# A change to a kernel

A Trainium2 kernel in raw Bass. Each change is traced through the code before it is run; then its result is given, and at the end why.

## The inputs

From the reference program:

~~~python
kernel_name = 'mk_adj_resnorm_d2_adj_r2_10c3be'
~~~

The reference program's inputs, by name, type and shape:

~~~text
x: float32 [128, 64, 384]
adj: float32 [128, 64, 64]
L0_gnn_Wq: float32 [384, 384]
L0_gnn_bq: float32 [384]
L0_gnn_Wk: float32 [384, 384]
L0_gnn_bk: float32 [384]
L0_gnn_Wv: float32 [384, 384]
L0_gnn_bv: float32 [384]
L0_gnn_beta: float32 []
L1_gnn_Wl: float32 [2, 384, 384]
L1_gnn_bl: float32 [2, 384]
L1_gnn_Ws: float32 [2, 384, 384]
L1_gnn_bs: float32 [2, 384]
L1_gnn_Wr: float32 [2, 384, 384]
L1_gnn_br: float32 [2, 384]
L1_gnn_ln_w: float32 [2, 384]
L1_gnn_ln_b: float32 [2, 384]
~~~

## The kernel

This version passes the check below.

~~~python
from contextlib import ExitStack
import concourse.bass as bass
from concourse import mybir
F32 = mybir.dt.float32
F32R = mybir.dt.float32r
ALU = mybir.AluOpType
ACT = mybir.ActivationFunctionType
ENG = mybir.EngineType
AX_X = mybir.AxisListType.X
B, N, D, H = 128, 64, 384, 12
HD = D // H
P = 128
KC = D // P
GRAPHS = P // N
T = 2
TOK = T * P
UNITS = B * N // TOK
ROWG = P // HD
HC = H // ROWG
PAIRS = H // 2
VW = HD + 1
NW = 9
BANK = 512
STAGES_BEFORE, STAGES_AFTER = 2, 1
LOOP_FROM, LOOP_TO = 4, 28
NEG = 9000000000000000.0
SCALE_ATT = float(HD) ** -0.5
SCALE_DI = float(D) ** -0.5
EPS_OUTER, EPS_INNER, EPS_SUM = 1e-5, 1e-12, 1e-10
EARLY, MID, LATE, FINAL = 2, 1, 0, -1
LEFT, RIGHT, SELF = 0, 1, 2
class Step:
    def __init__(self, it, par):
        self.it, self.par, self.fixed = it, par, isinstance(it, int)
    def has(self, stage):
        return not self.fixed or 0 <= 2 * self.it + self.par + stage < UNITS
    def unit(self, stage):
        return self.it * 2 + (self.par + stage)
    def slot(self, stage):
        return (self.par + stage) % 2
    def count(self, stage, per, k):
        const = (self.par + stage) * per + k
        if self.fixed:
            value = 2 * self.it * per + const
            return value if value > 0 else None
        assert LOOP_FROM * per + const > 0
        return self.it * (2 * per) + const
    def dma_count(self, stage):
        const = (self.par + stage) // 2 + 1
        if self.fixed:
            value = 16 * (self.it + const)
            return value if value > 0 else None
        assert LOOP_FROM // 2 + const > 0
        return self.it * 16 + 16 * const
def need(eng, sem, value):
    if value is not None:
        eng.wait_ge(sem, value)
def steps(nc, engine, emit):
    for s in range(-STAGES_BEFORE, LOOP_FROM):
        emit(Step(s // 2, s % 2))
    with nc.Fori(LOOP_FROM // 2, LOOP_TO // 2, engines=(engine,), hint_back_edge=True) as it:
        emit(Step(it, 0))
        emit(Step(it, 1))
    for s in range(LOOP_TO, UNITS + STAGES_AFTER):
        emit(Step(s // 2, s % 2))
def resnorm_kernel(nc, x, xT, adj, w, bq, bk, bv, beta, bl, bs, br, ln_w, ln_b, out):
    ctx = ExitStack()
    with ctx:
        def sb(name, shape, dt=F32):
            return ctx.enter_context(nc.sbuf_tensor(name, shape, dt))
        def sem(name):
            return ctx.enter_context(nc.semaphore(name))
        w_hi = sb("w_hi", [P, NW, KC, D], F32R)
        w_lo = sb("w_lo", [P, NW, KC, D], F32R)
        rows = sb("rows", [P, 11, D])
        bq_col = sb("bq_col", [P, KC])
        bk_col = sb("bk_col", [P, KC])
        beta_col = sb("beta_col", [P, 1])
        ident = sb("ident", [P, P])
        mask_lr = sb("mask_lr", [P, 2, P])
        diag_sel = sb("diag_sel", [P, N])
        bv_row = rows[:, 0, :]
        lay_row = [[rows[:, 1 + 5 * l + m, :] for m in range(5)] for l in range(2)]
        G_ROW, BETA_ROW = 3, 4
        x_in = sb("x_in", [P, 2, T, D])
        xT_in = sb("xT_in", [P, 2, KC, TOK])
        adj_in = sb("adj_in", [P, 2, T, N])
        adj_late = sb("adj_late", [P, 2, T, N])
        xT_hi = sb("xT_hi", [P, KC, TOK], F32R)
        xT_lo = sb("xT_lo", [P, KC, TOK], F32R)
        qT = sb("qT", [P, KC, TOK])
        kT = sb("kT", [P, KC, TOK])
        v_stage = sb("v_stage", [P, T, H, VW])
        v_halves = sb("v_halves", [P, T, GRAPHS, H * VW])
        adj_beta = sb("adj_beta", [P, T, N])
        score_add = sb("score_add", [P, T, N])
        probs = sb("probs", [P, T, HC, 2, 2, N])
        row_max = sb("row_max", [P, T * H])
        pT = sb("pT", [P, T * PAIRS, P])
        r_sum = sb("r_sum", [P, T, H])
        h0 = sb("h0", [P, 2, T, D])
        hT = sb("hT", [P, T, KC, P])
        hT_hi = sb("hT_hi", [P, T, KC, P], F32R)
        hT_lo = sb("hT_lo", [P, T, KC, P], F32R)
        u_max = sb("u_max", [P, T])
        u_bias = sb("u_bias", [P, T])
        e_di = sb("e_di", [P, T, N])
        z_di = sb("z_di", [P, T])
        delta = sb("delta", [P, T, 2, N])
        delta_sum = sb("delta_sum", [P, T])
        diag_junk = sb("diag_junk", [P, T, N])
        diag = sb("diag", [P, T])
        den = sb("den", [P, T])
        r_den = sb("r_den", [P, T])
        r_diag = sb("r_diag", [P, T])
        hlr_hi = sb("hlr_hi", [P, T, 2, D], F32R)
        hlr_lo = sb("hlr_lo", [P, T, 2, D], F32R)
        aT = sb("aT", [P, T, 2, P])
        aT_hi = sb("aT_hi", [P, T, 2, P], F32R)
        aT_lo = sb("aT_lo", [P, T, 2, P], F32R)
        late = sb("late", [P, 14 * D])
        hlr = late[:, 0:4 * D].rearrange("p (t m d) -> p t m d", t=T, m=2)
        h_self = late[:, 4 * D:6 * D].rearrange("p (t d) -> p t d", t=T)
        c = late[:, 6 * D:8 * D].rearrange("p (t d) -> p t d", t=T)
        h1 = late[:, 8 * D:10 * D].rearrange("p (t d) -> p t d", t=T)
        y_out = late[:, 10 * D:14 * D].rearrange("p (s t d) -> p s t d", s=2, t=T)
        RAW = 14 // KC
        w_raw = [late[:, r * KC * D:(r + 1) * KC * D].rearrange("p (k d) -> p k d", k=KC)
                 for r in range(RAW)]
        ln0_six, ln0_mv, ln0_rstd = sb("ln0_six", [P, T, 6]), sb("ln0_mv", [P, T, 2]), sb("ln0_rstd", [P, T])
        ln1_six, ln1_mv, ln1_rstd = sb("ln1_six", [P, T, 6]), sb("ln1_mv", [P, T, 2]), sb("ln1_rstd", [P, T])
        ln2_six, ln2_mv, ln2_rstd = sb("ln2_six", [P, T, 6]), sb("ln2_mv", [P, T, 2]), sb("ln2_rstd", [P, T])
        ln0_var, ln1_var, ln2_var = sb("ln0_var", [P, T]), sb("ln1_var", [P, T]), sb("ln2_var", [P, T])
        minus_half = sb("minus_half", [P, T])
        bank = [ctx.enter_context(nc.psum_tensor(f"bank{i}", [P, BANK], F32)) for i in range(8)]
        S_BANKS = bank[0:4]
        PT_BANKS = bank[0:3]
        O_BANKS = [bank[3], bank[0]]
        QK_BANKS = bank[1:4]
        V_BANKS = [bank[0], bank[1]]
        HT_BANKS = [bank[4], bank[5]]
        U_BANK = bank[6]
        HLR_BANKS = [bank[7], bank[4], bank[5], bank[6]]
        AT_BANK = bank[7]
        SELF_BANKS = [bank[4], bank[5]]
        CTX_BANKS = [bank[6], bank[7]]
        consts_in, cols_in = sem("consts_in"), sem("cols_in")
        raw_in = [sem(f"raw_in{r}") for r in range(RAW)]
        w_hi_set, w_lo_set = sem("w_hi_set"), sem("w_lo_set")
        bq_scaled = sem("bq_scaled")
        mask_steps, consts_set, v_cleared = sem("mask_steps"), sem("consts_set"), sem("v_cleared")
        x_loaded = [sem(f"x_loaded{i}") for i in range(2)]
        xT_loaded = [sem(f"xT_loaded{i}") for i in range(2)]
        adj_loaded = [sem(f"adj_loaded{i}") for i in range(2)]
        xhi_ready, xlo_ready = sem("xhi_ready"), sem("xlo_ready")
        qk_psum, qk_ready = sem("qk_psum"), sem("qk_ready")
        v_psum, v_staged, v_moved = sem("v_psum"), sem("v_staged"), sem("v_moved")
        adj_kept, adj_scaled = sem("adj_kept"), sem("adj_scaled")
        neg_ready, add_ready = sem("neg_ready"), sem("add_ready")
        s_psum, s_masked, max_ready = sem("s_psum"), sem("s_masked"), sem("max_ready")
        s_shifted, p_ready = sem("s_shifted"), sem("p_ready")
        pT_psum, pT_ready = sem("pT_psum"), sem("pT_ready")
        o_psum, r_sum_ready, o_scaled = sem("o_psum"), sem("r_sum_ready"), sem("o_scaled")
        x_added = sem("x_added")
        ln0_stats, ln0_aggr, h0_ready = (sem(n) for n in ("ln0_stats", "ln0_aggr", "h0_ready"))
        ln0_eps, ln0_rs = sem("ln0_eps"), sem("ln0_rs")
        hT_psum = sem("hT_psum")
        hT_ready, hThi_ready, hTlo_ready = sem("hT_ready"), sem("hThi_ready"), sem("hTlo_ready")
        u_psum, u_max_ready, u_bias_ready = sem("u_psum"), sem("u_max_ready"), sem("u_bias_ready")
        e_ready, delta_ready, diag_ready = sem("e_ready"), sem("delta_ready"), sem("diag_ready")
        den_ready, r_den_ready, r_diag_ready = sem("den_ready"), sem("r_den_ready"), sem("r_diag_ready")
        hlr_psum, hlr_ready, hlrhi_ready, hlrlo_ready = (
            sem(n) for n in ("hlr_psum", "hlr_ready", "hlrhi_ready", "hlrlo_ready"))
        aT_psum, aT_masked, aThi_ready, aTlo_ready = (
            sem(n) for n in ("aT_psum", "aT_masked", "aThi_ready", "aTlo_ready"))
        self_psum, self_ready, self_scaled = sem("self_psum"), sem("self_ready"), sem("self_scaled")
        ctx_psum, ctx_ready = sem("ctx_psum"), sem("ctx_ready")
        ln1_stats, ln1_aggr, ln1_g, ln1_done = (
            sem(n) for n in ("ln1_stats", "ln1_aggr", "ln1_g", "ln1_done"))
        ln1_eps, ln1_rs = sem("ln1_eps"), sem("ln1_rs")
        h1_ready = sem("h1_ready")
        sum_ready = sem("sum_ready")
        ln2_stats, ln2_aggr, y_ready = (sem(n) for n in ("ln2_stats", "ln2_aggr", "y_ready"))
        ln2_eps, ln2_rs = sem("ln2_eps"), sem("ln2_rs")
        y_stored = [sem(f"y_stored{i}") for i in range(2)]
        def need_alone(eng, st, sem, value):
            if not st.fixed:
                eng.wait_ge(consts_set, 1)
            need(eng, sem, value)
        block = ctx.enter_context(nc.Block())
        @block.sync
        def _(sp):
            def load_xT(st, ahead):
                need_alone(sp, st, xlo_ready, st.count(ahead - 2, 1, 1))
                slot = st.slot(ahead)
                sp.dma_start(xT_in[:, slot], xT[st.unit(ahead)]).then_inc(xT_loaded[slot], 16)
            def load_x(st, ahead):
                slot = st.slot(ahead)
                need_alone(sp, st, x_added, st.count(ahead - 2, 2, 2))
                sp.dma_start(x_in[:, slot], x[st.unit(ahead)]).then_inc(x_loaded[slot], 16)
                sp.dma_start(adj_in[:, slot], adj[st.unit(ahead)]).then_inc(adj_loaded[slot], 16)
            def raw_weight(n):
                if n >= RAW:
                    sp.wait_ge(w_hi_set, n - RAW + 1)
                    sp.wait_ge(w_lo_set, n - RAW + 1)
                sp.dma_start(w_raw[n % RAW], w[n]).then_inc(raw_in[n % RAW], 16)
            sp.dma_start(xT_in[:, 0], xT[0]).then_inc(xT_loaded[0], 16)
            sp.dma_start(w_raw[0], w[0]).then_inc(raw_in[0], 16)
            sp.dma_start(bq_col[:, :], bq).then_inc(cols_in, 16)
            sp.dma_start(bk_col[:, :], bk).then_inc(cols_in, 16)
            sp.dma_start(beta_col[:, :], beta.partition_broadcast(P)).then_inc(cols_in, 16)
            for n in range(1, RAW):
                raw_weight(n)
            for at, vector in enumerate([bv] + [v[l] for l in range(2) for v in (bl, br, bs, ln_w, ln_b)]):
                sp.dma_start(rows[:, at, :], vector.partition_broadcast(P)).then_inc(consts_in, 16)
            for n in range(RAW, NW):
                raw_weight(n)
            def step(st):
                if st.has(EARLY + 1):
                    load_xT(st, EARLY + 1)
                if st.has(MID + 1):
                    load_x(st, MID + 1)
                if st.has(FINAL):
                    need_alone(sp, st, y_ready, st.count(FINAL, 2, 2))
                    slot = st.slot(FINAL)
                    sp.dma_start(out[st.unit(FINAL)], y_out[:, slot]).then_inc(y_stored[slot], 16)
                if st.has(EARLY):
                    need_alone(sp, st, v_staged, st.count(EARLY, 2, 2))
                    if st.fixed and st.unit(EARLY) == 0:
                        sp.wait_ge(v_cleared, 2)
                    for g in range(GRAPHS):
                        for half in range(2):
                            src = v_stage[g * N:(g + 1) * N, :, half * PAIRS:(half + 1) * PAIRS, :]
                            dst = v_halves[half * N:(half + 1) * N, :, g, half * PAIRS * VW:(half + 1) * PAIRS * VW]
                            sp.dma_start(dst, src.rearrange("p t h d -> p t (h d)")).then_inc(v_moved, 16)
            steps(nc, ENG.SP, step)
            for slot in range(2):
                sp.wait_ge(y_stored[slot], 16 * UNITS // 2)
        @block.tensor
        def _(pe):
            def product(o, pairs):
                last = len(pairs) - 1
                for n, ((l_hi, l_lo), (r_hi, r_lo)) in enumerate(pairs):
                    nc.tensor.matmul(o, l_hi, r_hi, start=n == 0, stop=False)
                    nc.tensor.matmul(o, l_hi, r_lo, start=False, stop=False)
                    done = nc.tensor.matmul(o, l_lo, r_hi, start=False, stop=n == last)
                return done
            def weight(n, kc, lo=0, hi=D):
                return w_hi[:, n, kc, lo:hi], w_lo[:, n, kc, lo:hi]
            def project_qk(st):
                need(pe, xhi_ready, st.count(EARLY, 1, 1))
                need(pe, xlo_ready, st.count(EARLY, 1, 1))
                if st.fixed and st.unit(EARLY) == 0:
                    pe.wait_ge(w_hi_set, 2)
                    pe.wait_ge(w_lo_set, 2)
                need(pe, o_scaled, st.count(MID, 2, 1))
                for m in range(KC):
                    for n in range(2):
                        done = product(QK_BANKS[m][:, n * TOK:(n + 1) * TOK],
                                       [(weight(n, kc, m * P, (m + 1) * P), (xT_hi[:, kc, :], xT_lo[:, kc, :]))
                                        for kc in range(KC)])
                    done.then_inc(qk_psum, 1)
            def project_v(st):
                if st.fixed and st.unit(EARLY) == 0:
                    pe.wait_ge(w_hi_set, 3)
                    pe.wait_ge(w_lo_set, 3)
                need(pe, o_scaled, st.count(MID, 2, 2))
                need(pe, qk_ready, st.count(EARLY, 6, 2))
                for t in range(T):
                    tok = slice(t * P, (t + 1) * P)
                    product(V_BANKS[t][:, 0:D],
                            [((xT_hi[:, kc, tok], xT_lo[:, kc, tok]), weight(2, kc)) for kc in range(KC)]
                            ).then_inc(v_psum, 1)
            def scores(st):
                need(pe, qk_ready, st.count(MID, 6, 6))
                need(pe, v_staged, st.count(MID, 2, 2))
                for t in range(T):
                    for m in range(HC):
                        for g in range(GRAPHS):
                            tok = slice(t * P + g * N, t * P + (g + 1) * N)
                            for r in range(ROWG):
                                part = slice(r * HD, (r + 1) * HD)
                                col = (t * HC + m) * N
                                done = nc.tensor.matmul(S_BANKS[r][g * N:(g + 1) * N, col:col + N],
                                                        qT[part, m, tok], kT[part, m, tok], start=True, stop=True)
                done.then_inc(s_psum, 1)
            def transpose_probs(st):
                for t in range(T):
                    need(pe, p_ready, st.count(MID, 2, t + 1))
                    for j in range(PAIRS):
                        n = t * PAIRS + j
                        m, r = j // 2, j % 2
                        done = nc.tensor.transpose(PT_BANKS[n // 4][:, (n % 4) * P:(n % 4 + 1) * P],
                                                   probs[:, t, m, r].rearrange("p s k -> p (s k)"), ident[:, :])
                        if n % 4 == 3:
                            done.then_inc(pT_psum, 1)
            def attend(st):
                need(pe, v_moved, st.count(MID, 64, 64))
                for t in range(T):
                    need(pe, pT_ready, st.count(MID, 3, 2 + t))
                    o = O_BANKS[t][:, 0:H * VW].rearrange("p (h d) -> p h d", h=H)
                    for g in range(GRAPHS):
                        v = v_halves[:, t, g, :].rearrange("p (s j d) -> p s j d", s=2, j=PAIRS)
                        for j in range(PAIRS):
                            h = ROWG * (j // 2) + j % 2
                            done = nc.tensor.matmul(o[g * N:(g + 1) * N, h:h + 3:2, :],
                                                    pT[:, t * PAIRS + j, g * N:(g + 1) * N],
                                                    v[:, :, j, :], start=True, stop=True)
                    done.then_inc(o_psum, 1)
            def transpose_h(st, l):
                for t in range(T):
                    if l == 0:
                        need(pe, h0_ready, st.count(LATE, 2, t + 1))
                        src = h0[:, st.slot(LATE), t, :]
                    else:
                        need(pe, h1_ready, st.count(LATE, 2, t + 1))
                        src = h1[:, t, :]
                    need(pe, self_ready, st.count(LATE, 4, 2 * l + t + 1 - 2))
                    for kc in range(KC):
                        done = nc.tensor.transpose(HT_BANKS[t][:, kc * P:(kc + 1) * P],
                                                   src[:, kc * P:(kc + 1) * P], ident[:, :])
                    done.then_inc(hT_psum, 1)
            def gram(st, l):
                need(pe, ctx_ready, st.count(LATE, 4, 2 * l + 1 - 2))
                for t in range(T):
                    need(pe, hT_ready, st.count(LATE, 4, 2 * l + t + 1))
                    for g in range(GRAPHS):
                        for kc in range(KC):
                            a = hT[:, t, kc, g * N:(g + 1) * N]
                            done = nc.tensor.matmul(U_BANK[g * N:(g + 1) * N, t * N:(t + 1) * N], a, a,
                                                    start=kc == 0, stop=kc == KC - 1)
                done.then_inc(u_psum, 1)
            def project_h(st, l, t, m, dst):
                return product(dst[:, 0:D], [((hT_hi[:, t, kc, :], hT_lo[:, t, kc, :]), weight(3 + 3 * l + m, kc))
                                             for kc in range(KC)])
            def project_sides(st, l):
                if st.fixed and st.unit(LATE) == 0 and l == 0:
                    pe.wait_ge(w_hi_set, NW)
                    pe.wait_ge(w_lo_set, NW)
                for t in range(T):
                    need(pe, hThi_ready, st.count(LATE, 4, 2 * l + t + 1))
                    need(pe, hTlo_ready, st.count(LATE, 4, 2 * l + t + 1))
                    for m in (LEFT, RIGHT):
                        if t == 0 and m == LEFT:
                            need(pe, ctx_ready, st.count(LATE, 4, 2 * l + 2 - 2))
                        if t == 1 and m == RIGHT:
                            need(pe, e_ready, st.count(LATE, 4, 2 * l + 2))
                        project_h(st, l, t, m, HLR_BANKS[2 * t + m]).then_inc(hlr_psum, 1)
            def transpose_delta(st, l):
                need(pe, hlr_ready, st.count(LATE, 8, 4 * l + 1))
                for t in range(T):
                    need(pe, delta_ready, st.count(LATE, 4, 2 * l + t + 1))
                    done = nc.tensor.transpose(AT_BANK[:, t * P:(t + 1) * P],
                                               delta[:, t, :, :].rearrange("p s k -> p (s k)"), ident[:, :])
                done.then_inc(aT_psum, 1)
            def project_self(st, l):
                for t in range(T):
                    need(pe, hlr_ready, st.count(LATE, 8, 4 * l + 2 + t))
                    project_h(st, l, t, SELF, SELF_BANKS[t]).then_inc(self_psum, 1)
            def mix(st, l):
                need(pe, aThi_ready, st.count(LATE, 2, l + 1))
                need(pe, aTlo_ready, st.count(LATE, 2, l + 1))
                need(pe, hlr_ready, st.count(LATE, 8, 4 * l + 4))
                for t in range(T):
                    need(pe, hlrhi_ready, st.count(LATE, 8, 4 * l + 2 * t + 2))
                    need(pe, hlrlo_ready, st.count(LATE, 8, 4 * l + 2 * t + 2))
                    product(CTX_BANKS[t][:, 0:D],
                            [((aT_hi[:, t, m, :], aT_lo[:, t, m, :]), (hlr_hi[:, t, m, :], hlr_lo[:, t, m, :]))
                             for m in (LEFT, RIGHT)]).then_inc(ctx_psum, 1)
            pe.wait_ge(consts_set, 1)
            def step(st):
                if st.has(LATE):
                    transpose_h(st, 0)
                if st.has(MID):
                    scores(st)
                if st.has(LATE):
                    gram(st, 0)
                    project_sides(st, 0)
                    transpose_delta(st, 0)
                    project_self(st, 0)
                if st.has(MID):
                    transpose_probs(st)
                if st.has(LATE):
                    mix(st, 0)
                if st.has(MID):
                    attend(st)
                if st.has(EARLY):
                    project_qk(st)
                if st.has(LATE):
                    transpose_h(st, 1)
                if st.has(EARLY):
                    project_v(st)
                if st.has(LATE):
                    gram(st, 1)
                    project_sides(st, 1)
                    transpose_delta(st, 1)
                    project_self(st, 1)
                    mix(st, 1)
            steps(nc, ENG.PE, step)
        @block.scalar
        def _(act):
            act.wait_ge(cols_in, 48)
            nc.scalar.mul(bq_col[:, :], bq_col[:, :], SCALE_ATT).then_inc(bq_scaled, 1)
            act.wait_ge(bq_scaled, 1)
            def split_weight(n):
                act.wait_ge(raw_in[n % RAW], 16 * (n // RAW + 1))
                nc.scalar.activation(w_hi[:, n], w_raw[n % RAW], ACT.Copy).then_inc(w_hi_set, 1)
            def split_x(st):
                slot = st.slot(EARLY)
                need(act, xT_loaded[slot], st.dma_count(EARLY))
                need(act, v_psum, st.count(EARLY - 1, 2, 2))
                need(act, xlo_ready, st.count(EARLY - 1, 1, 1))
                nc.scalar.activation(xT_hi[:, :, :], xT_in[:, slot], ACT.Copy).then_inc(xhi_ready, 1)
            def scale_adj(st):
                slot = st.slot(MID)
                need(act, adj_loaded[slot], st.dma_count(MID))
                need(act, delta_ready, st.count(MID - 2, 4, 4))
                nc.scalar.activation(adj_late[:, slot], adj_in[:, slot], ACT.Copy).then_inc(adj_kept, 1)
                need(act, add_ready, st.count(MID - 1, 1, 1))
                nc.scalar.activation(adj_beta[:, :, :], adj_in[:, slot], ACT.Copy,
                                     scale=beta_col[:, 0:1]).then_inc(adj_scaled, 1)
            def take_qk(st):
                for m in range(KC):
                    need(act, qk_psum, st.count(EARLY, 3, m + 1))
                    nc.scalar.activation(qT[:, m, :], QK_BANKS[m][:, 0:TOK], ACT.Identity,
                                         bias=bq_col[:, m:m + 1], scale=SCALE_ATT).then_inc(qk_ready, 1)
                    nc.scalar.activation(kT[:, m, :], QK_BANKS[m][:, TOK:2 * TOK], ACT.Identity,
                                         bias=bk_col[:, m:m + 1]).then_inc(qk_ready, 1)
            def exp_scores(st, t):
                need(act, s_shifted, st.count(MID, 2, t + 1))
                nc.scalar.activation(probs[:, t], probs[:, t], ACT.Exp).then_inc(p_ready, 1)
            def take_pT(st):
                need(act, o_psum, st.count(MID - 1, 2, 2))
                for n in range(3):
                    need(act, pT_psum, st.count(MID, 3, n + 1))
                    nc.scalar.activation(pT[:, 4 * n:4 * n + 4, :].rearrange("p j q -> p (j q)"),
                                         PT_BANKS[n][:, :], ACT.Copy).then_inc(pT_ready, 1)
            def take_hT(st, l):
                for t in range(T):
                    need(act, hT_psum, st.count(LATE, 4, 2 * l + t + 1))
                    src = HT_BANKS[t][:, 0:D].rearrange("p (k i) -> p k i", k=KC)
                    nc.scalar.activation(hT[:, t], src, ACT.Copy).then_inc(hT_ready, 1)
                    need(act, hTlo_ready, st.count(LATE, 4, 2 * l + t + 1 - 2))
                    nc.scalar.activation(hT_hi[:, t], src, ACT.Copy).then_inc(hThi_ready, 1)
            def exp_gram(st, l):
                need(act, u_bias_ready, st.count(LATE, 2, l + 1))
                for t in range(T):
                    nc.scalar.activation(e_di[:, t], U_BANK[:, t * N:(t + 1) * N], ACT.Exp,
                                         bias=u_bias[:, t:t + 1], scale=SCALE_DI,
                                         accum_out=z_di[:, t:t + 1]).then_inc(e_ready, 1)
            def sides_hi(st, l, t):
                for m in (LEFT, RIGHT):
                    k = 2 * t + m + 1
                    need(act, hlr_ready, st.count(LATE, 8, 4 * l + k))
                    need(act, ctx_psum, st.count(LATE, 4, 2 * l + t + 1 - 2))
                    need(act, hlrlo_ready, st.count(LATE, 8, 4 * l + k - 4))
                    nc.scalar.activation(hlr_hi[:, t, m], hlr[:, t, m], ACT.Copy).then_inc(hlrhi_ready, 1)
            def aT_high(st, l):
                need(act, aT_masked, st.count(LATE, 4, 2 * l + 2))
                need(act, ctx_psum, st.count(LATE, 4, 2 * l))
                nc.scalar.activation(aT_hi[:, :, :, :], aT[:, :, :, :], ACT.Copy).then_inc(aThi_ready, 1)
            def scale_self(st, l):
                need(act, r_diag_ready, st.count(LATE, 2, l + 1))
                for t in range(T):
                    need(act, self_ready, st.count(LATE, 4, 2 * l + t + 1))
                    nc.scalar.activation(h_self[:, t], h_self[:, t], ACT.Copy,
                                         scale=r_diag[:, t:t + 1]).then_inc(self_scaled, 1)
            def relu(st):
                for t in range(T):
                    need(act, ln1_done, st.count(LATE, 4, t + 1))
                    need(act, hT_psum, st.count(LATE - 1, 4, 2 + t + 1))
                    nc.scalar.activation(h1[:, t], c[:, t], ACT.Relu).then_inc(h1_ready, 1)
            split_weight(0)
            split_weight(1)
            split_weight(2)
            def step(st):
                late, mid = st.has(LATE), st.has(MID)
                if late:
                    take_hT(st, 0)
                if st.has(EARLY):
                    split_x(st)
                if mid:
                    scale_adj(st)
                if st.fixed and st.unit(EARLY) == 0:
                    for n in range(3, NW):
                        split_weight(n)
                if late:
                    exp_gram(st, 0)
                    sides_hi(st, 0, 0)
                if mid:
                    exp_scores(st, 0)
                    exp_scores(st, 1)
                if late:
                    sides_hi(st, 0, 1)
                    aT_high(st, 0)
                    scale_self(st, 0)
                if mid:
                    take_pT(st)
                if late:
                    relu(st)
                if st.has(EARLY):
                    take_qk(st)
                if late:
                    take_hT(st, 1)
                    exp_gram(st, 1)
                    sides_hi(st, 1, 0)
                    sides_hi(st, 1, 1)
                    aT_high(st, 1)
                    scale_self(st, 1)
            steps(nc, ENG.Activation, step)
        @block.vector
        def _(dve):
            def split_weight(n):
                dve.wait_ge(w_hi_set, n + 1)
                dve.wait_ge(raw_in[n % RAW], 16 * (n // RAW + 1))
                nc.vector.tensor_tensor(w_lo[:, n], w_raw[n % RAW], w_hi[:, n].bitcast(F32),
                                        ALU.subtract).then_inc(w_lo_set, 1)
            def norm_stats(st, stage, per, k, src, src_sem, six, mv, var, eps, s_six, s_mv, s_eps):
                for t in range(T):
                    need(dve, src_sem, st.count(stage, per, k + t + 1))
                    nc.vector.bn_stats(six[:, t], src(t)).then_inc(s_six, 1)
                for t in range(T):
                    need_alone(dve, st, s_six, st.count(stage, per, k + t + 1))
                    nc.vector.bn_aggr(mv[:, t], six[:, t]).then_inc(s_mv, 1)
                need(dve, s_mv, st.count(stage, per, k + T))
                nc.vector.tensor_scalar(var[:, :], mv[:, :, 1], eps, None, ALU.add).then_inc(s_eps, 1)
            def normalize(st, stage, src, dst, mv, rstd, s_rstd, ready):
                need(dve, s_rstd, st.count(stage, 1, 1))
                for t in range(T):
                    nc.vector.tensor_scalar(dst(t), src(t), mv[:, t, 0:1], rstd[:, t:t + 1],
                                            ALU.subtract, ALU.mult).then_inc(ready, 1)
            def stage_v(st):
                if st.fixed and st.unit(EARLY) == 0:
                    dve.wait_ge(consts_in, 11 * 16)
                    dve.wait_ge(v_cleared, 2)
                need(dve, v_moved, st.count(EARLY - 1, 64, 64))
                for t in range(T):
                    need(dve, v_psum, st.count(EARLY, 2, t + 1))
                    nc.vector.tensor_tensor(v_stage[:, t, :, 0:HD],
                                            V_BANKS[t][:, 0:D].rearrange("p (h d) -> p h d", h=H),
                                            bv_row.rearrange("p (h d) -> p h d", h=H), ALU.add
                                            ).then_inc(v_staged, 1)
            def make_add(st):
                slot = st.slot(MID)
                need(dve, adj_loaded[slot], st.dma_count(MID))
                nc.vector.tensor_scalar(score_add[:, :, :], adj_in[:, slot], 0.0, 1.0, ALU.is_gt, ALU.subtract
                                        ).then_inc(neg_ready, 1)
                need(dve, adj_scaled, st.count(MID, 1, 1))
                need(dve, neg_ready, st.count(MID, 1, 1))
                nc.vector.scalar_tensor_tensor(out=score_add[:, :, :], in0=score_add[:, :, :], scalar=NEG,
                                               in1=adj_beta[:, :, :], op0=ALU.mult, op1=ALU.add
                                               ).then_inc(add_ready, 1)
            def mask_scores(st):
                need(dve, s_psum, st.count(MID, 1, 1))
                need(dve, add_ready, st.count(MID, 1, 1))
                need(dve, pT_psum, st.count(MID - 1, 3, 3))
                add = score_add[:, :, :].unsqueeze(2).to_broadcast([P, T, HC, N])
                for r in range(ROWG):
                    nc.vector.tensor_tensor(probs[:, :, :, r % 2, r // 2, :],
                                            S_BANKS[r][:, 0:T * HC * N].rearrange("p (t m k) -> p t m k", t=T, m=HC),
                                            add, ALU.add).then_inc(s_masked, 1)
                need(dve, s_masked, st.count(MID, 4, 4))
                for t in range(T):
                    nc.vector.tensor_reduce(row_max[:, t * H:(t + 1) * H],
                                            probs[:, t].rearrange("p m r s k -> p (m r s) k"), AX_X, ALU.max
                                            ).then_inc(max_ready, 1)
            def heads_out(st):
                for t in range(T):
                    need(dve, o_psum, st.count(MID, 2, t + 1))
                    o = O_BANKS[t][:, 0:H * VW].rearrange("p (h d) -> p h d", h=H)
                    nc.vector.reciprocal(r_sum[:, t, :], o[:, :, HD]).then_inc(r_sum_ready, 1)
                    need(dve, r_sum_ready, st.count(MID, 2, t + 1))
                    nc.vector.tensor_tensor(h0[:, st.slot(MID), t, :].rearrange("p (h d) -> p h d", h=H),
                                            o[:, :, 0:HD], r_sum[:, t, :].unsqueeze(2).to_broadcast([P, H, HD]),
                                            ALU.mult).then_inc(o_scaled, 1)
            def norm_outer(st):
                slot = st.slot(MID)
                norm_stats(st, MID, 2, 0, lambda t: h0[:, slot, t], x_added, ln0_six, ln0_mv, ln0_var,
                           EPS_OUTER, ln0_stats, ln0_aggr, ln0_eps)
                normalize(st, MID, lambda t: h0[:, slot, t], lambda t: h0[:, slot, t],
                          ln0_mv, ln0_rstd, ln0_rs, h0_ready)
            def hT_low(st, l):
                for t in range(T):
                    need(dve, hThi_ready, st.count(LATE, 4, 2 * l + t + 1))
                    nc.vector.tensor_tensor(hT_lo[:, t], HT_BANKS[t][:, 0:D].rearrange("p (k i) -> p k i", k=KC),
                                            hT_hi[:, t].bitcast(F32), ALU.subtract).then_inc(hTlo_ready, 1)
            def max_gram(st, l):
                need(dve, u_psum, st.count(LATE, 2, l + 1))
                nc.vector.tensor_reduce(u_max[:, :], U_BANK[:, 0:T * N].rearrange("p (t k) -> p t k", t=T),
                                        AX_X, ALU.max).then_inc(u_max_ready, 1)
                need(dve, u_max_ready, st.count(LATE, 2, l + 1))
                nc.vector.tensor_scalar(u_bias[:, :], u_max[:, :], -SCALE_DI, None, ALU.mult
                                        ).then_inc(u_bias_ready, 1)
            def make_delta(st, l):
                slot = st.slot(LATE)
                need(dve, adj_kept, st.count(LATE, 1, 1))
                need(dve, aT_psum, st.count(LATE, 2, l))
                for t in range(T):
                    need(dve, e_ready, st.count(LATE, 4, 2 * l + t + 1))
                    nc.vector.tensor_tensor(delta[:, t], e_di[:, t].unsqueeze(1).to_broadcast([P, 2, N]),
                                            adj_late[:, slot, t].unsqueeze(1).to_broadcast([P, 2, N]),
                                            ALU.mult).then_inc(delta_ready, 1)
                need(dve, delta_ready, st.count(LATE, 4, 2 * l + 2))
                nc.vector.tensor_reduce(delta_sum[:, :], delta[:, :, 0, :], AX_X, ALU.add).then_inc(diag_ready, 1)
                sel = diag_sel[:, :].unsqueeze(1).to_broadcast([P, T, N])
                nc.vector.tensor_tensor(diag_junk[:, :, :], delta[:, :, 0, :], sel, ALU.mult).then_inc(diag_ready, 1)
                need(dve, diag_ready, st.count(LATE, 6, 3 * l + 1))
                nc.vector.scalar_tensor_tensor(out=den[:, :], in0=z_di[:, :], scalar=EPS_SUM, in1=delta_sum[:, :],
                                               op0=ALU.mult, op1=ALU.add).then_inc(den_ready, 1)
                need(dve, diag_ready, st.count(LATE, 6, 3 * l + 2))
                nc.vector.tensor_reduce(diag[:, :], diag_junk[:, :, :], AX_X, ALU.add).then_inc(diag_ready, 1)
                need(dve, den_ready, st.count(LATE, 2, l + 1))
                nc.vector.reciprocal(r_den[:, :], den[:, :]).then_inc(r_den_ready, 1)
                need(dve, r_den_ready, st.count(LATE, 2, l + 1))
                need(dve, diag_ready, st.count(LATE, 6, 3 * l + 3))
                nc.vector.tensor_tensor(r_diag[:, :], diag[:, :], r_den[:, :], ALU.mult).then_inc(r_diag_ready, 1)
            def sides_bias(st, l, t, m):
                k = 2 * t + m + 1
                need(dve, hlr_psum, st.count(LATE, 8, 4 * l + k))
                need(dve, hlrlo_ready, st.count(LATE, 8, 4 * l + k - 4))
                nc.vector.tensor_tensor(hlr[:, t, m], HLR_BANKS[2 * t + m][:, 0:D], lay_row[l][m], ALU.add
                                        ).then_inc(hlr_ready, 1)
            def mask_aT(st, l):
                need(dve, aT_psum, st.count(LATE, 2, l + 1))
                for m in (LEFT, RIGHT):
                    nc.vector.tensor_tensor(aT[:, :, m, :], AT_BANK[:, 0:T * P].rearrange("p (t i) -> p t i", t=T),
                                            mask_lr[:, m, :].unsqueeze(1).to_broadcast([P, T, P]), ALU.mult
                                            ).then_inc(aT_masked, 1)
                need(dve, aT_masked, st.count(LATE, 4, 2 * l + 2))
                need(dve, aThi_ready, st.count(LATE, 2, l + 1))
                nc.vector.tensor_tensor(aT_lo[:, :, :, :], aT[:, :, :, :], aT_hi[:, :, :, :].bitcast(F32),
                                        ALU.subtract).then_inc(aTlo_ready, 1)
            def self_bias(st, l):
                for t in range(T):
                    need(dve, self_psum, st.count(LATE, 4, 2 * l + t + 1))
                    nc.vector.tensor_tensor(h_self[:, t], SELF_BANKS[t][:, 0:D], lay_row[l][SELF], ALU.add
                                            ).then_inc(self_ready, 1)
            def make_ctx(st, stage, l):
                need(dve, r_den_ready, st.count(stage, 2, l + 1))
                if l == 1:
                    need(dve, h1_ready, st.count(stage, 2, 2))
                for t in range(T):
                    need(dve, ctx_psum, st.count(stage, 4, 2 * l + t + 1))
                    need(dve, self_scaled, st.count(stage, 4, 2 * l + t + 1))
                    nc.vector.scalar_tensor_tensor(out=c[:, t], in0=CTX_BANKS[t][:, 0:D], scalar=r_den[:, t:t + 1],
                                                   in1=h_self[:, t], op0=ALU.mult, op1=ALU.add
                                                   ).then_inc(ctx_ready, 1)
            def norm_inner(st, stage, l):
                norm_stats(st, stage, 4, 2 * l, lambda t: c[:, t], ctx_ready, ln1_six, ln1_mv, ln1_var,
                           EPS_INNER, ln1_stats, ln1_aggr, ln1_eps)
                for t in range(T):
                    nc.vector.scalar_tensor_tensor(out=c[:, t], in0=c[:, t], scalar=ln1_mv[:, t, 0:1],
                                                   in1=lay_row[l][G_ROW], op0=ALU.subtract, op1=ALU.mult
                                                   ).then_inc(ln1_g, 1)
                for t in range(T):
                    need(dve, ln1_g, st.count(stage, 4, 2 * l + t + 1))
                    need(dve, ln1_rs, st.count(stage, 2, l + 1))
                    nc.vector.scalar_tensor_tensor(out=c[:, t], in0=c[:, t], scalar=ln1_rstd[:, t:t + 1],
                                                   in1=lay_row[l][BETA_ROW], op0=ALU.mult, op1=ALU.add
                                                   ).then_inc(ln1_done, 1)
            def final(st):
                slot = st.slot(FINAL)
                norm_inner(st, FINAL, 1)
                for t in range(T):
                    need(dve, ln1_done, st.count(FINAL, 4, 2 + t + 1))
                    nc.vector.scalar_tensor_tensor(out=c[:, t], in0=c[:, t], scalar=0.0, in1=h0[:, slot, t],
                                                   op0=ALU.max, op1=ALU.add).then_inc(sum_ready, 1)
                norm_stats(st, FINAL, 2, 0, lambda t: c[:, t], sum_ready, ln2_six, ln2_mv, ln2_var,
                           EPS_OUTER, ln2_stats, ln2_aggr, ln2_eps)
                need(dve, y_stored[slot], st.dma_count(FINAL - 2))
                normalize(st, FINAL, lambda t: c[:, t], lambda t: y_out[:, slot, t],
                          ln2_mv, ln2_rstd, ln2_rs, y_ready)
            split_weight(0)
            split_weight(1)
            split_weight(2)
            def step(st):
                late, mid = st.has(LATE), st.has(MID)
                if st.has(FINAL):
                    make_ctx(st, FINAL, 1)
                if st.fixed and st.unit(EARLY) == 0:
                    for n in range(3, NW):
                        split_weight(n)
                if late:
                    hT_low(st, 0)
                if mid:
                    make_add(st)
                if st.has(FINAL):
                    final(st)
                if mid:
                    mask_scores(st)
                if late:
                    max_gram(st, 0)
                    sides_bias(st, 0, 0, LEFT)
                    make_delta(st, 0)
                    sides_bias(st, 0, 0, RIGHT)
                    sides_bias(st, 0, 1, LEFT)
                    sides_bias(st, 0, 1, RIGHT)
                    mask_aT(st, 0)
                    self_bias(st, 0)
                    make_ctx(st, LATE, 0)
                    norm_inner(st, LATE, 0)
                if mid:
                    heads_out(st)
                    norm_outer(st)
                if late:
                    hT_low(st, 1)
                if st.has(EARLY):
                    stage_v(st)
                if late:
                    max_gram(st, 1)
                    sides_bias(st, 1, 0, LEFT)
                    make_delta(st, 1)
                    sides_bias(st, 1, 0, RIGHT)
                    sides_bias(st, 1, 1, LEFT)
                    sides_bias(st, 1, 1, RIGHT)
                    mask_aT(st, 1)
                    self_bias(st, 1)
            steps(nc, ENG.DVE, step)
        @block.gpsimd
        def _(pool):
            made = [0]
            def then(ins):
                made[0] += 1
                ins.then_inc(mask_steps, 1)
                pool.wait_ge(mask_steps, made[0])
            then(nc.gpsimd.memset(ident[:, :], 0.0))
            then(nc.gpsimd.affine_select(out=ident[:, :], in_=ident[:, :], compare_op=ALU.not_equal, fill=1.0,
                                         base=0, pattern=[[-1, P]], channel_multiplier=1))
            then(nc.gpsimd.memset(mask_lr[:, :, :], 1.0))
            then(nc.gpsimd.affine_select(out=mask_lr[:, LEFT, :], in_=mask_lr[:, LEFT, :], compare_op=ALU.is_gt,
                                         fill=0.0, base=0, pattern=[[-1, P]], channel_multiplier=1))
            then(nc.gpsimd.affine_select(out=mask_lr[:, LEFT, 0:N], in_=mask_lr[:, LEFT, 0:N], compare_op=ALU.is_gt,
                                         fill=0.0, base=N, pattern=[[0, N]], channel_multiplier=-1))
            then(nc.gpsimd.affine_select(out=mask_lr[:, RIGHT, :], in_=mask_lr[:, RIGHT, :], compare_op=ALU.is_gt,
                                         fill=0.0, base=0, pattern=[[1, P]], channel_multiplier=-1))
            then(nc.gpsimd.affine_select(out=mask_lr[:, RIGHT, N:P], in_=mask_lr[:, RIGHT, N:P], compare_op=ALU.is_ge,
                                         fill=0.0, base=-N, pattern=[[0, N]], channel_multiplier=1))
            then(nc.gpsimd.memset(diag_sel[:, :], 0.0))
            for g in range(GRAPHS):
                then(nc.gpsimd.affine_select(out=diag_sel[:, :], in_=diag_sel[:, :], compare_op=ALU.not_equal,
                                             fill=1.0, base=-g * N, pattern=[[-1, N]], channel_multiplier=1))
            then(nc.gpsimd.memset(minus_half[:, :], -0.5))
            nc.gpsimd.memset(v_stage[:, :, :, HD:VW], 1.0).then_inc(v_cleared, 1)
            nc.gpsimd.memset(v_halves[:, :, :, :], 0.0).then_inc(v_cleared, 1)
            pool.wait_ge(v_cleared, 2)
            nc.gpsimd.memset(diag_junk[:, 0, 0:1], 0.0).then_inc(consts_set, 1)
            def split_x(st):
                need(pool, xhi_ready, st.count(EARLY, 1, 1))
                slot = st.slot(EARLY)
                need(pool, xT_loaded[slot], st.dma_count(EARLY))
                nc.gpsimd.tensor_tensor(xT_lo[:, :, :], xT_in[:, slot], xT_hi[:, :, :].bitcast(F32), ALU.subtract
                                        ).then_inc(xlo_ready, 1)
            def shift_scores(st):
                for t in range(T):
                    need(pool, max_ready, st.count(MID, 2, t + 1))
                    s = probs[:, t].rearrange("p m r s k -> p (m r s) k")
                    nc.gpsimd.tensor_tensor(s, s, row_max[:, t * H:(t + 1) * H].unsqueeze(2).to_broadcast([P, H, N]),
                                            ALU.subtract).then_inc(s_shifted, 1)
            def sides_low(st, l):
                for t in range(T):
                    need(pool, ctx_psum, st.count(LATE, 4, 2 * l + t + 1 - 2))
                    for m in (LEFT, RIGHT):
                        need(pool, hlrhi_ready, st.count(LATE, 8, 4 * l + 2 * t + m + 1))
                        nc.gpsimd.tensor_tensor(hlr_lo[:, t, m], hlr[:, t, m], hlr_hi[:, t, m].bitcast(F32),
                                                ALU.subtract).then_inc(hlrlo_ready, 1)
            def add_x(st):
                slot = st.slot(MID)
                need(pool, x_loaded[slot], st.dma_count(MID))
                for t in range(T):
                    need(pool, o_scaled, st.count(MID, 2, t + 1))
                    nc.gpsimd.tensor_tensor(h0[:, slot, t], h0[:, slot, t], x_in[:, slot, t], ALU.add
                                            ).then_inc(x_added, 1)
            def inverse_root(st, stage, per, k, s_eps, var, rstd, s_rstd):
                need(pool, s_eps, st.count(stage, per, k))
                nc.gpsimd.tensor_tensor(rstd[:, :], var[:, :], minus_half[:, :], ALU.pow).then_inc(s_rstd, 1)
            def step(st):
                if st.has(EARLY):
                    split_x(st)
                if st.has(FINAL):
                    inverse_root(st, FINAL, 2, 2, ln1_eps, ln1_var, ln1_rstd, ln1_rs)
                    inverse_root(st, FINAL, 1, 1, ln2_eps, ln2_var, ln2_rstd, ln2_rs)
                if st.has(MID):
                    shift_scores(st)
                if st.has(LATE):
                    sides_low(st, 0)
                    inverse_root(st, LATE, 2, 1, ln1_eps, ln1_var, ln1_rstd, ln1_rs)
                if st.has(MID):
                    add_x(st)
                    inverse_root(st, MID, 1, 1, ln0_eps, ln0_var, ln0_rstd, ln0_rs)
                if st.has(LATE):
                    sides_low(st, 1)
            steps(nc, ENG.Pool, step)
_SHAPE = (B, N, D)
def kernel(x, adj, L0_gnn_Wq, L0_gnn_bq, L0_gnn_Wk, L0_gnn_bk, L0_gnn_Wv, L0_gnn_bv, L0_gnn_beta,
           L1_gnn_Wl, L1_gnn_bl, L1_gnn_Ws, L1_gnn_bs, L1_gnn_Wr, L1_gnn_br, L1_gnn_ln_w, L1_gnn_ln_b):
    import numpy as np
    import concourse.bacc as bacc
    from concourse.bass_utils import run_bass_kernel_spmd
    f = lambda a: np.ascontiguousarray(np.asarray(a))
    by_half = lambda a: a.reshape(a.shape[:-1] + (HC, 2, 2, HD)).swapaxes(-4, -3).reshape(a.shape)
    Wv, bv = by_half(np.asarray(L0_gnn_Wv)), by_half(np.asarray(L0_gnn_bv))
    weights = [np.asarray(L0_gnn_Wq), np.asarray(L0_gnn_Wk), Wv]
    for l in range(2):
        weights += [np.asarray(m)[l].T for m in (L1_gnn_Wl, L1_gnn_Wr, L1_gnn_Ws)]
    x, adj = np.asarray(x), np.asarray(adj)
    arrays = {
        "x": f(x.reshape(UNITS, T, P, D).transpose(0, 2, 1, 3)),
        "xT": f(x.reshape(UNITS, TOK, KC, P).transpose(0, 3, 2, 1)),
        "adj": f(adj.reshape(UNITS, T, P, N).transpose(0, 2, 1, 3)),
        "w": f(np.stack([m.reshape(KC, P, D).transpose(1, 0, 2) for m in weights])),
        "bq": f(np.asarray(L0_gnn_bq).reshape(KC, P).T),
        "bk": f(np.asarray(L0_gnn_bk).reshape(KC, P).T),
        "bv": f(bv),
        "beta": f(np.asarray(L0_gnn_beta).reshape(1)),
        "bl": f(L1_gnn_bl), "bs": f(L1_gnn_bs), "br": f(L1_gnn_br),
        "ln_w": f(L1_gnn_ln_w), "ln_b": f(L1_gnn_ln_b),
    }
    nc = bacc.Bacc("TRN2", target_bir_lowering=False, num_devices=1)
    args = {k: nc.dram_tensor(f"in_{k}", a.shape, F32, kind="ExternalInput").ap() for k, a in arrays.items()}
    out = nc.dram_tensor("out", (UNITS, P, T, D), F32, kind="ExternalOutput").ap()
    resnorm_kernel(nc, out=out, **args)
    r = run_bass_kernel_spmd(nc, [{f"in_{k}": a for k, a in arrays.items()}], core_ids=[0])
    return r.results[0]["out"].transpose(0, 2, 1, 3).reshape(_SHAPE)
~~~

## The check

Each version is built for the chip and then run in the instruction-level simulator with its race detector on. The run must end, and the outputs must be finite and agree with the reference within bounds. A version can fail by a data race, a semaphore race, a deadlock, NaN or inf, wrong values, a read of memory that it has not written, or a refusal by the build. The simulator fills memory that was never written with NaN and refuses most reads of bytes that still belong to an earlier tile. The race detector takes semaphore waits and drains, with what follows from them, as order. Queue order serves between TensorE's matmuls and transposes, except in the row-tile case below; on another engine it does not order a compute instruction's write after an earlier compute instruction's read, whatever the distance. It also counts as data races, when nothing orders them, two engines on one PSUM bank and 32-partition quadrant, reads included; two matmuls from different row tiles of one tiling mode into one bank and quadrant; and two Pool instructions in which different Q7 cores both read or both write the same 16 partitions, the cores being counted from each operand's start partition. A wait on an engine's compute instruction covers its earlier compute instructions. Most reads of SBUF or PSUM bytes last written under another tensor's name are refused, padding included.

## Change 1, to the kernel above

~~~diff
--- before.py
+++ after.py
@@ -639,6 +639,8 @@
                 need(dve, r_den_ready, st.count(stage, 2, l + 1))
                 if l == 1:
                     need(dve, h1_ready, st.count(stage, 2, 2))
+                else:
+                    need(dve, y_ready, st.count(stage - 1, 2, 2))
                 for t in range(T):
                     need(dve, ctx_psum, st.count(stage, 4, 2 * l + t + 1))
                     need(dve, self_scaled, st.count(stage, 4, 2 * l + t + 1))
@@ -684,12 +686,11 @@
                     hT_low(st, 0)
                 if mid:
                     make_add(st)
-                if st.has(FINAL):
-                    final(st)
+                if late:
+                    max_gram(st, 0)
                 if mid:
                     mask_scores(st)
                 if late:
-                    max_gram(st, 0)
                     sides_bias(st, 0, 0, LEFT)
                     make_delta(st, 0)
                     sides_bias(st, 0, 0, RIGHT)
@@ -697,6 +698,9 @@
                     sides_bias(st, 0, 1, RIGHT)
                     mask_aT(st, 0)
                     self_bias(st, 0)
+                if st.has(FINAL):
+                    final(st)
+                if late:
                     make_ctx(st, LATE, 0)
                     norm_inner(st, LATE, 0)
                 if mid:
@@ -756,8 +760,8 @@
                     s = probs[:, t].rearrange("p m r s k -> p (m r s) k")
                     nc.gpsimd.tensor_tensor(s, s, row_max[:, t * H:(t + 1) * H].unsqueeze(2).to_broadcast([P, H, N]),
                                             ALU.subtract).then_inc(s_shifted, 1)
-            def sides_low(st, l):
-                for t in range(T):
+            def sides_low(st, l, tiles=range(T)):
+                for t in tiles:
                     need(pool, ctx_psum, st.count(LATE, 4, 2 * l + t + 1 - 2))
                     for m in (LEFT, RIGHT):
                         need(pool, hlrhi_ready, st.count(LATE, 8, 4 * l + 2 * t + m + 1))
@@ -776,13 +780,16 @@
             def step(st):
                 if st.has(EARLY):
                     split_x(st)
+                if st.has(LATE):
+                    sides_low(st, 0, [0])
+                if st.has(MID):
+                    shift_scores(st)
+                if st.has(LATE):
+                    sides_low(st, 0, [1])
                 if st.has(FINAL):
                     inverse_root(st, FINAL, 2, 2, ln1_eps, ln1_var, ln1_rstd, ln1_rs)
                     inverse_root(st, FINAL, 1, 1, ln2_eps, ln2_var, ln2_rstd, ln2_rs)
-                if st.has(MID):
-                    shift_scores(st)
                 if st.has(LATE):
-                    sides_low(st, 0)
                     inverse_root(st, LATE, 2, 1, ln1_eps, ln1_var, ln1_rstd, ln1_rs)
                 if st.has(MID):
                     add_x(st)
~~~

### Trace

1. The hunks in order.
- `make_ctx`: for l == 0 a new `need(dve, y_ready, st.count(stage - 1, 2, 2))`. Touches semaphore y_ready and guards `c`.
- DVE `step`, first hunk: `final(st)` leaves its place before `mask_scores`, and `max_gram(st, 0)` (bank 6, u_max, u_bias) moves in front of `mask_scores`.
- DVE `step`, second hunk: `final(st)` now stands after `self_bias(st, 0)` and before `make_ctx(st, LATE, 0)`. Touches c, h0, ln1_*, ln2_*, y_out.
- `sides_low` takes a list of tiles, default both.
- Pool `step`: `sides_low(0,[0])`, `shift_scores`, `sides_low(0,[1])`, then both FINAL inverse roots, then the LATE one. Touches hlr_lo, probs, ln1_rstd, ln2_rstd.

2. Count of the new wait. It runs only with stage = LATE, so `stage - 1` is FINAL. At s=0, 2·0 + (0-1)·2 + 2 = 0, so None. At s=1 (it=0, par=1) it is 0·2+2 = 2, the two increments of unit 0. In the loop, par 0 has const 0 and the assert sees 4·2+0 = 8 > 0; at it=2 the wait is 8, which is units 0..3, and unit 3 is FINAL at s=4. At s=31 (it=15, par 1) it is 60+2 = 62, units 0..30. `final(st)` of the same step precedes it on DVE, so it can be met. y_ready is raised only by `normalize` on DVE and never cleared, so no other increment can meet the wait.

3. Does `make_ctx(LATE, 0)` overwrite `c` under `final`? The last readers of c in `final` are the two `normalize` operations, which carry `.then_inc(ready, 1)` with y_ready. The new wait covers both. ACT's earlier read of c, in `relu`, is covered by `need(dve, h1_ready, ...)` in `make_ctx(FINAL, 1)`.

4. `make_ctx(FINAL, 1)` reads r_den and h_self. Formerly `final` followed at once and waited on ctx_ready; now `make_delta(0)` writes r_den and `self_bias(0)` writes h_self before `final`. DVE queue order does not serve for a write after a read, so a chain is needed. PE `project_sides` at t=0, LEFT has `need(pe, ctx_ready, st.count(LATE, 4, 2 * l + 2 - 2))`, which at l=0 is 4u: every ctx_ready of earlier units, both tiles of the FINAL call included. Its matmul raises hlr_psum to 8u+1, and DVE `sides_bias(0,0,LEFT)` waits for that before `make_delta`. For unit u=5: ctx_ready 20, then hlr_psum 41. The reads are complete before r_den and h_self are written, so the removed neighbour is not missed.

5. Other writes that now precede `final`.
- u_max and u_bias in `max_gram`: the previous ACT reads of u_bias ended in e_ready, which `make_delta(1)` of the previous step waited for. The u_max read precedes u_bias_ready, which ACT needed first.
- delta waits on aT_psum. delta_sum, diag_junk and den are covered by den_ready, diag_ready and r_den_ready in the previous `make_delta`. r_diag's ACT reads and diag's read are covered by self_scaled in `make_ctx(FINAL,1)`.
- aT and aT_lo: the previous `mix` waits aThi and aTlo, then raises ctx_psum, which `make_ctx(FINAL,1)` waits on.
- ACT rewrites z_di and e_di after u_bias_ready, now perhaps earlier in time. DVE had waited den_ready and delta_ready before `max_gram`.
None of these buffers is read by `final`, which uses c, h0, lay_row, ln1, ln2 and y_out.

6. h0. `final` reads slot (par-1)%2, and `heads_out(MID)` writes (par+1)%2, the same slot. `final` still comes first in program order, and its second `norm_stats` waits on sum_ready for both t, raised by the reads of h0. The write is ordered.

7. ln1 buffers: `norm_inner(FINAL,1)` and `norm_inner(LATE,0)` are now closer.
- ln1_six: its `bn_aggr` reads are covered by the wait on ln1_aggr.
- ln1_mv: the ln1_g operations read it, and DVE waits ln1_g per tile. The addition that makes ln1_var reads it before ln1_eps, then Pool, then ln1_rs, which DVE waits for.
- ln1_var: Pool's read is covered by ln1_rs.
- ln1_rstd: Pool's next write waits ln1_eps 2u+1, raised after DVE waited ln1_done for both tiles in `final`.
The counts rise in order, 2u for FINAL and 2u+1 for LATE. In ln2, ln2_mv and ln2_rstd are last read by the operations raising y_ready, now waited on by DVE before the next step.

8. Could the new order deadlock? Step s=u, inside the loop.
- DVE: `max_gram` needs u_psum. PE runs `transpose_h`, `scores`, `gram`; `gram` needs ctx_ready 4u-1 (given by the first DVE block) and hT_ready from ACT, whose `take_hT` is first. `hT_low` and `make_add` wait on ACT's `take_hT` and `scale_adj`, both ahead of ACT's `exp_gram`.
- `mask_scores` needs s_psum, already raised ahead of `gram`.
- `sides_bias(0,0,*)` and `make_delta` need hlr_psum and e_ready from `exp_gram`. ACT `sides_hi(0,0)` then serves Pool `sides_low(0,[0])`.
- Pool `shift_scores` needs max_ready, raised by `mask_scores`. ACT `exp_scores` follows, then `sides_hi(0,1)`, then `aT_high`.
- No link needs `final`.
- DVE `mask_aT` needs aThi_ready, which needs `exp_scores` and therefore `shift_scores`. Pool now runs that before the FINAL roots, so Pool is not stuck on ln1_eps from a `final` that waits behind `mask_aT`. The cycle is avoided by the Pool hunk.
- `self_bias` needs PE `project_self`, which follows `transpose_delta` and needs no FINAL result. Then `final` meets its roots on Pool.

9. Later consumers. PE `mix(0)` needs hlrlo from both `sides_low` calls, ahead of the roots on Pool. SP waits y_ready FINAL before v_staged EARLY, and DVE issues `final` before `stage_v`. `attend` needs v_moved of the MID unit, moved one step earlier. `final` waits y_stored for unit u-3, stored two steps before. ACT `relu` waits ln1_done after `final`; `take_pT` ahead of it does not need `final`.

10. Edge trips. At s=32 only FINAL exists: DVE runs `make_ctx` and `final`, Pool the two roots. At s=0 there is no FINAL, and Pool runs `sides_low`, `shift_scores`, `sides_low` and the LATE root. At s=-1 only `shift_scores` and the MID work remain. `if late:` and `has(LATE)` agree everywhere.

11. Pool overlap and PSUM. `sides_low` waits ctx_psum 4u-1 or 4u before writing hlr_lo, as before, and every Pool operand starts at partition 0, so each core keeps its own partitions. `max_gram` reads bank 6; PE's next write there, HLR_BANKS[3], waits e_ready, which follows u_bias_ready and so that read. `mask_scores` reads banks 0..3; `transpose_probs` waits p_ready, reached only after s_masked. Delaying `mask_scores` opens no collision.

12. Weighing: no buffer, operand or shape is new, and no fault is left. The riskiest change is the r_den and h_self rewrite without `final`'s ctx_ready waits in front of it, closed by PE's wait on ctx_ready 4u ahead of hlr_psum. The rewrite of c is closed by the new y_ready wait. The forecast is a pass.

Verdict before the run: it passes the check (chance of passing: 93 in 100).

### Result

The version passed the check. It also gave the right result on a Trainium2 chip.

## Why change 1 passed

A near version failed with a data race:

~~~text
RaceCondition: Single-core race (core 0)
WRITE(late) without proper synchronization with prior op READ(late) which is DVE instruction #154, but this WRITE is only synchronized with DVE instructions through #153.
[cut]
~~~

From that version to this one:

~~~diff
--- before.py
+++ after.py
@@ -640,4 +640,6 @@
                 if l == 1:
                     need(dve, h1_ready, st.count(stage, 2, 2))
+                else:
+                    need(dve, y_ready, st.count(stage - 1, 2, 2))
                 for t in range(T):
                     need(dve, ctx_psum, st.count(stage, 4, 2 * l + t + 1))
~~~

The rule comes from the check: queue order on VectorE does not order a write after an earlier read. Change 1 puts `final(st)` directly before `make_ctx(st, LATE, 0)`. `final` ends with two `normalize` operations that read `c[:, t]`, a view of `late`; `make_ctx` then writes `c[:, t]`. Its other waits, `r_den_ready`, `ctx_psum` and `self_scaled`, do not depend on those reads.

The added `need(dve, y_ready, st.count(stage - 1, 2, 2))` does: both reads carry `y_ready`, and the count takes in both tiles of the FINAL unit.

The near version differs only by that wait and fails with WRITE(late) against READ(late), DVE #154, ordered only through #153. The message does not name the pair. Likely #153 is the addition raising `ln2_eps`, covered through Pool by `ln2_rs`, and #154 is the first `normalize` read.

Before the change, `final` stood ahead of `mask_scores` and `max_gram`. Their waits on DVE's own later operations, `s_masked` and `u_max_ready`, covered the reads before `make_ctx`. The near version on a chip is not run.

The trace in hindsight. Step 3 decided it: it names the `normalize` reads of `c` and the `y_ready` wait that covers them, and the near version's race confirms that this wait is needed. Step 2's counts hold on recount: None at s=0, 2 at s=1, 8 at it=2 and 62 at s=31. Step 4's 20 and 41 for unit 5 also hold.

Step 10 is false in "At s=-1 only `shift_scores` and the MID work remain": EARLY is unit 1 there, so Pool also runs `split_x`. Step 4 is also wrong in "Formerly `final` followed at once": `hT_low(st, 0)` and `make_add(st)` stood between `make_ctx(st, FINAL, 1)` and `final(st)`. Nothing in the verdict depends on either.

The pass agrees with step 8's finding of no deadlock. No step rested on left-out lines.

To carry over. When a block is moved next to code that rewrites a buffer it reads last on the same VectorE queue, check which later self-waits used to cover those reads, and that another wait that covers the reads, or an explicit drain, now takes their place.
